# A change to a kernel

A Trainium2 kernel in raw Bass. Each change is traced through the code before it is run; then its result is given, and at the end why.

## The inputs

From the reference program:

~~~python
kernel_name = 'mk_cond_seq_d2_seqx_r2_886ad0'
~~~

The reference program's inputs, by name, type and shape:

~~~text
x: float32 [8, 512, 512]
cond_2048: float32 [8, 1024]
mask_BxS_ik0: int32 [8, 512]
mask_BxSx1_fk1: float32 [8, 512, 1]
L0_cond_norm_scale: float32 [512]
L0_cond_norm_bias: float32 [512]
L0_cond_Wq: float32 [512, 512]
L0_cond_bq: float32 [512]
L0_cond_Wk: float32 [512, 512]
L0_cond_bk: float32 [512]
L0_cond_Wv: float32 [512, 512]
L0_cond_bv: float32 [512]
L0_cond_film_emb_W: float32 [1024, 1024]
L0_cond_film_emb_b: float32 [1024]
L0_cond_film_norm_scale: float32 [512]
L0_cond_film_norm_bias: float32 [512]
L0_cond_film_out_W: float32 [512, 512]
L0_cond_film_out_b: float32 [512]
L1_cond_ln_w: float32 [512]
L1_cond_ln_b: float32 [512]
L1_cond_Wq: float32 [512, 512]
L1_cond_bq: float32 [512]
L1_cond_Wk: float32 [512, 512]
L1_cond_bk: float32 [512]
L1_cond_Wv: float32 [512, 512]
L1_cond_bv: float32 [512]
L1_cond_W_emb: float32 [1024, 1024]
L1_cond_b_emb: float32 [1024]
L1_cond_ln2_w: float32 [512]
L1_cond_ln2_b: float32 [512]
L1_cond_W_out: float32 [512, 512]
L1_cond_b_out: float32 [512]
~~~

## The kernel

This version passes the check below. Parts that the changes do not touch are left out, as marked.

~~~python
from contextlib import ExitStack
import concourse.bass as bass
from concourse import mybir
F32 = mybir.dt.float32
F32R = mybir.dt.float32r
I32 = mybir.dt.int32
ALU = mybir.AluOpType
ACT = mybir.ActivationFunctionType
AX_X = mybir.AxisListType.X
P = 128
BATCHES, SEQ, DIM, EMB = 8, 512, 512, 1024
TILES = SEQ // P
CHUNKS = DIM // P
EMB_CHUNKS = EMB // P
LAYERS = 2
HEADS = (16, 8)
ITERS = LAYERS * BATCHES
EPS = 1e-5
MASKED_0 = -1e30
MASKED_1 = -1e6
Q, K, V, O = range(4)
# ... lines 22 to 31 stand in the diff
QUAD = 32
BLOCKS = DIM // QUAD
GROUP = 256
PARAMS = (4 + 2) * CHUNKS
LN_SCALE, LN_BIAS, FILM_SCALE, FILM_BIAS, FILM_EMB_BIAS = (r * CHUNKS for r in range(5))
def build_program(nc, a, out):
    with ExitStack() as ctx:
        def sb(name, shape, dt=F32):
            return ctx.enter_context(nc.sbuf_tensor(name, shape, dt))
        def sem(name):
            return ctx.enter_context(nc.semaphore(name))
        x_mid = nc.dram_tensor("x_between_layers", [BATCHES, SEQ, DIM], F32).ap()
        def rows(ap, b):
            return ap[b, :, :].rearrange("(p t) d -> p t d", t=TILES) if isinstance(b, int) else \
                ap[bass.ds(b, 1), :, :].rearrange("a (p t) d -> (a p) t d", t=TILES)
        source = (a["x"], x_mid)
        target = (x_mid, out)
        params = sb("params", [P, LAYERS, PARAMS])
        k_mask = sb("k_mask", [P, ITERS, TILES])
        v_mask = sb("v_mask", [P, ITERS, TILES])
# ... lines 52 to 55 left out
        film_sums = sb("film_sums", [P, 2 * CHUNKS, BATCHES])
        mask_top = sb("mask_top", [P, BATCHES])
        minus_half = sb("minus_half", [P, TILES])
        w_high = [sb(f"w_high_{n}", [P, CHUNKS, DIM], F32R) for n in "qkvo"]
        w_low = [sb(f"w_low_{n}", [P, CHUNKS, DIM], F32R) for n in "qkvo"]
        xT_high = sb("xT_high", [P, CHUNKS, SEQ], F32R)
# ... lines 62 to 68 stand in the diff
        y = sb("y", [P, TILES, DIM])
        x_in = sb("x_in", [P, TILES, DIM])
        x_res = sb("x_res", [P, TILES, DIM])
        xT = sb("xT", [P, 2, SEQ])
        gate = sb("gate", [P, 2, SEQ])
        k_max = sb("k_max", [P, DIM])
        k_turned = sb("k_turned", [P, BLOCKS, QUAD])
        k_shift_rows = sb("k_shift_rows", [P, DIM])
# ... lines 77 to 83 stand in the diff
        x_moments = sb("x_moments", [P, TILES, 2])
        x_var = sb("x_var", [P, TILES])
        x_rstd = sb("x_rstd", [P, TILES])
# ... lines 87 to 95 left out
        y_moments = sb("y_moments", [P, TILES, 2])
# ... lines 97 to 103 stand in the diff
        psum_w = ctx.enter_context(nc.psum_tensor("psum_w", [P, 2, DIM], F32))
        psum_k = ctx.enter_context(nc.psum_tensor("psum_k", [P, TILES, DIM], F32))
        quads = psum_k[:, :, :].rearrange("p a (b n) -> p (a b) n", n=GROUP)
        def head_view(tile, layer, extra=0):
            n = DIM // HEADS[layer] + extra
            return tile[:, 0:CHUNKS * n].rearrange("p (g n) -> p g n", n=n)
        def v_of(layer):
            n = DIM // HEADS[layer] + SUMS
# ... lines 112 to 136 stand in the diff
            sem("xT_psum"), sem("xT_ready"), sem("xT_high_ready"), sem("xT_low_ready"))
        k_psum, k_max_done, k_max_turned, k_top_step, bias_k_loaded = (
            sem("k_psum"), sem("k_max_done"), sem("k_max_turned"), sem("k_top_step"), sem("bias_k_loaded"))
# ... lines 140 to 142 left out
        q_psum, q_biased, q_max_done, q_shifted, q_exp_ready = (
            sem("q_psum"), sem("q_biased"), sem("q_max_done"), sem("q_shifted"), sem("q_exp_ready"))
# ... lines 145 to 150 left out
        yT_psum, gate_ready, g_high_ready, g_low_ready = (
            sem("yT_psum"), sem("gate_ready"), sem("g_high_ready"), sem("g_low_ready"))
# ... lines 153 to 155 left out
        table_loaded = sem("table_loaded")
        minus_half_ready, att_zeros_ready = sem("minus_half_ready"), sem("att_zeros_ready")
        waits_passed = sem("waits_passed")
        MASK_STEPS = 6
# ... lines 160 to 171 stand in the diff
        def run_iterations(eng, iteration, output_stage):
            for layer in range(LAYERS):
                first, last = layer * BATCHES, layer * BATCHES + BATCHES - 1
                iteration(layer, first, first > 0, True)
                with eng.Fori(first + 1, last) as i:
# ... lines 177 to 184 stand in the diff
            return (xT_high, xT_low) if fixed(j, ITERS - 1) else (gT_high, gT_low)
        LAST_0, FIRST_1 = BATCHES - 1, BATCHES
        @block.sync
        def _(sp):
            def key(layer, name):
# ... lines 190 to 234 stand in the diff
                         a["mask_BxSx1_fk1"].rearrange("b (p t) o -> p b (t o)", t=TILES)).then_inc(masks_loaded, 16)
            load_raw(1)
            load_bias(0, Q, bias_q[:, :], bias_q_loaded)
# ... lines 238 to 240 left out
            for layer in range(LAYERS):
                for quad in range(P // QUAD):
# ... lines 243 to 252 stand in the diff
                if with_next:
                    sp.wait_ge(xT_psum, CHUNKS * (i + 1))
                    load_x(i + 1, 1 if fixed(i, LAST_0) else layer)
                else:
                    sp.wait_ge(xT_psum, CHUNKS * ITERS)
                    sp.dma_start(x_in[:, :, :], rows(source[layer], i - BATCHES * layer)).then_inc(last_res_loaded, 16)
                if fixed(i, 0):
# ... lines 260 to 266 stand in the diff
                        load_raw(n)
                    sp.wait_ge(q_biased, TILES * BATCHES)
                    load_bias(1, Q, bias_q[:, :], bias_q_loaded)
# ... lines 270 to 291 left out
        def _(pe):
            def split_products(tiles, high, low, w, done, before=None):
                for c in range(CHUNKS):
                    if before is not None:
                        before(c)
                    for t, bank in tiles:
# ... lines 298 to 301 left out
                        if c == CHUNKS - 1:
                            mm.then_inc(done, 1)
            def project(tiles, m, done, before=None):
                split_products(tiles, xT_high, xT_low, m, done, before)
# ... lines 306 to 343 stand in the diff
                    pe.wait_ge(yn_ready, TILES * (j + 1))
                if c < 2:
                    pe.wait_ge(xT_ready, CHUNKS * (min(j + 2, ITERS) if isinstance(j, int) else j + 2) - 1 + c)
# ... lines 347 to 362 left out
            def output_stage(layer, j):
                turn_y(j, 2)
                turn_y(j, 3)
# ... lines 366 to 375 stand in the diff
                    mm = pe.transpose(condition_psum[:, c, :],
# ... lines 377 to 388 stand in the diff
                    pe.wait_ge(xT_low_ready, CHUNKS * i + c + 1)
# ... lines 390 to 403 left out
                def v_projection(t):
                    if t >= 2:
                        pe.wait_ge(v_ready, TILES * i + t - 1)
                    elif t == 1 and fixed(i, 0):
                        pe.wait_ge(emb_cols_ready, 2)
                    project([(t, psum_w[:, t % 2, :])], V, v_psum)
# ... lines 410 to 425 stand in the diff
                    if t < 2:
                        pe.wait_ge(v_ready, TILES * i + t + 3)
# ... lines 428 to 435 stand in the diff
                for g in range(CHUNKS):
                    for t in range(TILES):
                        for h in range(P // width):
                            of_head, at = slice(h * width, (h + 1) * width), g * P + h * width
                            mm = pe.matmul(att_psum_of(layer)[of_head, g, :], k_exp[:, t, at:at + width],
# ... lines 441 to 462 stand in the diff
                        mm = pe.transpose(psum_t[:, t % 2, c, :], q[:, t, c * P:(c + 1) * P], ident[:, :])
                    mm.then_inc(qT_psum, 1)
                def attend(t):
# ... lines 466 to 470 left out
                    for g in range(CHUNKS):
                        mm = pe.matmul(y_psum_of(t)[:, g, 0:BCOLS], qT[:, t, g, :], att_of[layer][:, g, :],
                                       start=True, stop=True)
                    mm.then_inc(y_psum, 1)
# ... lines 475 to 495 stand in the diff
                    if with_output:
# ... lines 497 to 505 stand in the diff
                    out_projection(out_layer, i - 1, 1)
# ... lines 507 to 511 left out
        @block.vector
# ... lines 513 to 523 stand in the diff
                    dve.bn_aggr(x_moments[:, t, :], x_stats[:, t, :]).then_inc(x_moments_done, 1)
            def next_xn(i):
                dve.wait_ge(x_scale_done, 2 * (i + 1))
                dve.wait_ge(x_moments_done, TILES * (i + 1))
                for t in range(TILES):
                    dve.tensor_scalar(x_in[:, t, :], x_in[:, t, :], x_moments[:, t, 0:1], x_rstd[:, t:t + 1],
# ... lines 530 to 538 stand in the diff
                    split_weight(layer, n, c)
            def split_first_x(c):
# ... lines 541 to 569 stand in the diff
                split_first_x(c - 1)
# ... lines 571 to 575 left out
            dve.tensor_scalar(v_mask[:, m0, :], masked_in[:, :, :], 1.0, None, ALU.not_equal).then_inc(masks_step, 1)
            dve.tensor_scalar(sum_mask[:, m0, :], masked_in[:, :, :], 1.0, None, ALU.not_equal).then_inc(masks_step, 1)
            dve.tensor_scalar(k_mask[:, m1, :], v_mask[:, m1, :], -1.0, 1.0, ALU.mult, ALU.add).then_inc(masks_step, 1)
# ... lines 579 to 588 stand in the diff
                shift = film_shift[:, at, :].rearrange("p b c -> p c b")
# ... lines 590 to 607 stand in the diff
                dve.transpose(k_turned[:, :, :].rearrange("p b r -> p (b r)"), k_max[:, :]).then_inc(k_max_turned, 1)
            def k_shift_of(i, layer):
                of_quad, other_half, of_half, other_quad, of_all, shift = (k_top[:, n, :] for n in range(6))
# ... lines 611 to 651 left out
            def output_stage(layer, j):
                split_gate(j, 2)
                split_gate(j, 3)
# ... lines 655 to 661 stand in the diff
                att = att_of[layer]
                if with_output:
                    normalise_y(i - 1)
                for t in range(TILES):
# ... lines 666 to 671 left out
                    else:
                        dve.wait_ge(k_max_done, TILES * i + t)
                        dve.scalar_tensor_tensor(out=k_max[:, :], in0=psum_k[:, t, :], scalar=mask,
# ... lines 675 to 686 stand in the diff
                if with_output:
                    split_gate(i - 1, 1)
                k_shift_of(i, layer)
# ... lines 690 to 701 stand in the diff
                    next_x(i + 1)
                for t in range(TILES):
                    dve.wait_ge(q_psum, TILES * i + t + 1)
                    dve.tensor_tensor(q[:, t, :], psum_w[:, t % 2, :], bias_q[:, :], ALU.add)\
                       .then_inc(q_biased, 1)
# ... lines 707 to 715 stand in the diff
                def of_row(col):
                    return col.unsqueeze(2).to_broadcast([P, CHUNKS, width])
                if fixed(i, layer * BATCHES):
# ... lines 719 to 734 left out
                else:
# ... lines 736 to 738 left out
                    for h in range(P // width):
                        of_head = slice(h * width, (h + 1) * width)
                        mm = dve.transpose(att[of_head, :, of_head], att_first[of_head])
# ... lines 742 to 755 stand in the diff
                    add_residual(i - 1, 2)
                for t in range(TILES):
                    if t == 2 and with_output and with_next:
# ... lines 759 to 774 left out
                if not with_next:
# ... lines 776 to 780 left out
# ... lines 781 to 787 stand in the diff
                    split_weights(1, 3)
            run_iterations(dve, iteration, output_stage)
        @block.scalar
# ... lines 791 to 808 stand in the diff
                    act.copy(xT_high[:, c, :], xT[:, c % 2, :]).then_inc(xT_high_ready, 1)
            def preload_silu():
# ... lines 811 to 819 stand in the diff
            split_weights(0, 2)
# ... lines 821 to 876 left out
        def _(pool):
            def scale_of(moments, var, rstd, count, done, i):
                wait_apart(pool, count, TILES * (i + 1))
# ... lines 880 to 885 stand in the diff
                    pool.tensor_tensor(xT_low[:, c, :], xT[:, c % 2, :], xT_high[:, c, :], ALU.subtract)\
                        .then_inc(xT_low_ready, 1)
            pool.memset(ident[:, :], 0.0).then_inc(consts_step, 1)
            pool.memset(emb_cols[:, :, :], 0.0).then_inc(emb_cols_ready, 1)
# ... lines 890 to 897 stand in the diff
                steps = [(att_of[layer][:, :, :], 0.0)]
                for h in range(P // width):
                    at = slice(h * width, (h + 1) * width)
# ... lines 901 to 944 left out
PARAM_NAMES = (
    ("L0_cond_norm_scale", "L0_cond_norm_bias", "L0_cond_film_norm_scale", "L0_cond_film_norm_bias",
     "L0_cond_film_emb_b"),
    ("L1_cond_ln_w", "L1_cond_ln_b", "L1_cond_ln2_w", "L1_cond_ln2_b", "L1_cond_b_emb"),
)
def kernel(**inputs):
    import numpy as np
    import concourse.bacc as bacc
# ... lines 953 to 958 stand in the diff
        value = np.ascontiguousarray(value)
        arrays[f"in_{name}"] = value
        aps[name] = nc.dram_tensor(f"in_{name}", value.shape, mybir.dt.from_np(value.dtype),
# ... lines 962 to 966 left out
~~~

## The check

Each version is built for the chip and then run in the instruction-level simulator with its race detector on. The run must end, and the outputs must be finite and agree with the reference within bounds. A version can fail by a data race, a semaphore race, a deadlock, NaN or inf, wrong values, a read of memory that it has not written, or a refusal by the build. The simulator fills memory that was never written with NaN and refuses most reads of bytes that still belong to an earlier tile.

## Change 1, to the kernel above

~~~diff
--- before.py
+++ after.py
@@ -22,10 +22,10 @@
 SPLIT_ORDER = (K, V, Q, O)
 FILM_PARTS = 4
 GROUP_COLS = P // CHUNKS
-RAW_PARTS = ([("weights", 0, m) for m in (K, V, Q)] + [("film", 0, n) for n in range(FILM_PARTS)]
-             + [("weights", 0, O)] + [("film", 1, n) for n in range(FILM_PARTS)]
-             + [("weights", 1, m) for m in SPLIT_ORDER])
-RAW_BEFORE_0, RAW_IN_0, RAW_IN_LAST_0 = 3, 10, 15
+RAW_PARTS = ([("weights", 0, m) for m in (K, V, Q)] + [("film", n, p) for n in range(LAYERS) for p in range(FILM_PARTS)]
+             + [("weights", 0, O)] + [("weights", 1, m) for m in SPLIT_ORDER])
+RAW_SLOTS = 3
+RAW_BEFORE_0, RAW_IN_0, RAW_IN_LAST_0 = 3, 14, 15
 SUMS = 2
 VCOLS = HEADS[0] * (DIM // HEADS[0] + SUMS)
 BCOLS = P + 4
@@ -62,7 +62,7 @@
         xT_low = sb("xT_low", [P, CHUNKS, SEQ], F32R)
         gT_high = sb("gT_high", [P, CHUNKS, SEQ], F32R)
         gT_low = sb("gT_low", [P, CHUNKS, SEQ], F32R)
-        raw = sb("raw_weights", [P, 2 * CHUNKS, DIM])
+        raw = sb("raw_weights", [P, RAW_SLOTS * CHUNKS, DIM])
         k_exp = sb("k_exp", [P, TILES, DIM])
         q = sb("q", [P, TILES, DIM])
         qT = sb("qT", [P, TILES, CHUNKS, P])
@@ -77,7 +77,6 @@
         bias_q = sb("bias_q", [P, DIM])
         bias_o = sb("bias_o", [P, DIM])
         bias_v = sb("bias_v", [P, CHUNKS * P // 2])
-        param_in = sb("param_in", [PARAMS, LAYERS, P])
         ident = sb("ident", [P, P])
         table_scratch = sb("table_scratch", [P, 2])
         x_stats = sb("x_stats", [P, TILES, 6])
@@ -97,7 +96,10 @@
         y_var = sb("y_var", [P, TILES])
         y_rstd = sb("y_rstd", [P, TILES])
         emb_cols = sb("emb_cols", [P, EMB_CHUNKS, GROUP_COLS])
-        group_sum = sb("group_sum", [P, BATCHES])
+        ones = sb("ones", [BATCHES, P])
+        last_masks = sb("last_masks", [P, BATCHES])
+        mask_diag = sb("mask_diag", [BATCHES, BATCHES])
+        mask_most = sb("mask_most", [BATCHES, 1])
         emb = gate[0:BATCHES, :, :].rearrange("p a n -> p (a n)")
         film_rows = gate[:, :, :].rearrange("p a n -> p (a n)")
         psum_t = ctx.enter_context(nc.psum_tensor("psum_t", [P, 2, CHUNKS, P], F32))
@@ -112,25 +114,24 @@
             return v[:, :, 0:HEADS[layer] * n].rearrange("p t (h n) -> p t h n", n=n)
         def att_psum_of(layer):
             return head_view(psum_k[:, 0, :], layer, SUMS)
-        film_rows_psum = psum_t[:, 1, :, :].rearrange("p c n -> p (c n)")
-        film_psum = psum_t[:, 1, :, :].rearrange("p a (c b) -> p (a c) b", b=BATCHES)[:, 0:2 * CHUNKS, :]
+        masks_turned_psum = psum_t[0:BATCHES, 1, 0, :]
+        masks_spread_psum = psum_t[:, 1, 1, 0:BATCHES]
         condition_psum = psum_w[:, 1, P:P + EMB_CHUNKS * BATCHES].rearrange("p (c b) -> p c b", b=BATCHES)
         def y_psum_of(t):
             at = CHUNKS * (t % 2)
             return quads[:, at:at + CHUNKS, :]
-        params_loaded = [sem("params_loaded_0"), sem("params_loaded_1")]
-        params_turned, params_ready = sem("params_turned"), sem("params_ready")
+        params_loaded = sem("params_loaded")
         masks_loaded, consts_step, masks_step = sem("masks_loaded"), sem("consts_step"), sem("masks_step")
         emb_loaded, emb_silu, emb_turned, emb_cols_ready = (
             sem("emb_loaded"), sem("emb_silu"), sem("emb_turned"), sem("emb_cols_ready"))
-        film_used, film_copied, film_turned, film_step, group_sum_ready = (
-            sem("film_used"), sem("film_copied"), sem("film_turned"), sem("film_step"), sem("group_sum_ready"))
-        raw_loaded = [sem("raw_loaded_0"), sem("raw_loaded_1")]
-        mask_rows_loaded, mask_top_step = [sem("mask_rows_loaded_0"), sem("mask_rows_loaded_1")], sem("mask_top_step")
+        film_used, film_copied, film_turned, film_added, film_step = (
+            sem("film_used"), sem("film_copied"), sem("film_turned"), sem("film_added"), sem("film_step"))
+        raw_loaded = [sem(f"raw_loaded_{n}") for n in range(RAW_SLOTS)]
+        masks_turned, masks_spread, mask_top_step = sem("masks_turned"), sem("masks_spread"), sem("mask_top_step")
         bias_q_loaded, bias_v_loaded, bias_o_loaded = (
             sem("bias_q_loaded"), sem("bias_v_loaded"), sem("bias_o_loaded"))
         w_high_ready, w_low_ready = sem("w_high_ready"), sem("w_low_ready")
-        x_tile_loaded = [sem(f"x_tile_loaded_{t}") for t in range(TILES)]
+        x_half_loaded, first_scale_done = [sem("x_half_loaded_0"), sem("x_half_loaded_1")], sem("first_scale_done")
         x_loaded, x_stats_done, x_moments_done, x_scale_done, xn_ready = (
             sem("x_loaded"), sem("x_stats_done"), sem("x_moments_done"), sem("x_scale_done"), sem("xn_ready"))
         xT_psum, xT_ready, xT_high_ready, xT_low_ready = (
@@ -160,12 +161,20 @@
         ATT_ZERO_PIECES = sum(1 + h // CHUNKS for h in HEADS)
         ATT_STEPS = 4
         K_TOP_STEPS = 11
-        FILM_STEPS = 6
+        FILM_STEPS = 5
+        MOST_STEPS = 3
+        def fixed(i, value):
+            return isinstance(i, int) and i == value
+        X_HALVES = (slice(0, TILES // 2), slice(TILES // 2, TILES))
+        def x_bank(i, c):
+            if fixed(i, 0) and c >= 2 or fixed(i, 1):
+                return psum_w[:, c % 2, :].rearrange("p (t n) -> p t n", n=P)
+            return psum_t[:, c % 2, :, :]
         block = ctx.enter_context(nc.Block())
-        def film_slot(layer, part):
-            n = RAW_PARTS.index(("film", layer, part))
-            return raw[:, n % 2 * CHUNKS:(n % 2 + 1) * CHUNKS, :], raw_loaded[n % 2], 16 * (n // 2 + 1)
-        mask_rows = [m[:, :, :] for m in (y, x_res)]
+        def raw_slot(part):
+            n = RAW_PARTS.index(part)
+            at = n % RAW_SLOTS * CHUNKS
+            return raw[:, at:at + CHUNKS, :], raw_loaded[n % RAW_SLOTS], 16 * (n // RAW_SLOTS + 1)
         def wait_apart(eng, semaphore, value):
             eng.wait_ge(semaphore, value)
             eng.sem_inc(waits_passed, 1)
@@ -177,8 +186,6 @@
                     iteration(layer, i, True, True)
                 iteration(layer, last, True, last + 1 < ITERS)
             output_stage(LAYERS - 1, ITERS - 1)
-        def fixed(i, value):
-            return isinstance(i, int) and i == value
         def residual_of(j):
             return x_in if fixed(j, ITERS - 1) else x_res
         def gated_of(j):
@@ -190,45 +197,37 @@
                 return a[("L0_cond_", "L1_cond_")[layer] + name]
             def load_raw(n):
                 kind, layer, part = RAW_PARTS[n]
-                if n >= 2:
-                    kind_before = RAW_PARTS[n - 2][0]
-                    used = sum(p[0] == kind_before for p in RAW_PARTS[:n - 1])
+                slot, loaded, _ = raw_slot(RAW_PARTS[n])
+                if n >= RAW_SLOTS:
+                    kind_before = RAW_PARTS[n - RAW_SLOTS][0]
+                    used = sum(p[0] == kind_before for p in RAW_PARTS[:n - RAW_SLOTS + 1])
                     if kind_before == "film":
                         sp.wait_ge(film_used, used)
                     else:
                         sp.wait_ge(w_low_ready, CHUNKS * used)
-                slot = raw[:, n % 2 * CHUNKS:(n % 2 + 1) * CHUNKS, :]
                 if kind == "film":
                     weights = key(layer, ("film_emb_W", "W_emb")[layer])[
                         part % 2 * EMB // 2:(part % 2 + 1) * EMB // 2, part // 2 * DIM:(part // 2 + 1) * DIM]
                 else:
                     weights = key(layer, NAMES[layer][part])
-                sp.dma_start(slot, weights.rearrange("(c p) n -> p c n", p=P)).then_inc(raw_loaded[n % 2], 16)
+                sp.dma_start(slot, weights.rearrange("(c p) n -> p c n", p=P)).then_inc(loaded, 16)
             def load_x(i, layer):
                 if layer:
                     sp.wait_ge(stored, 16 * (i - BATCHES + 1))
                 sp.dma_start(x_in[:, :, :], rows(source[layer], i - BATCHES * layer)).then_inc(x_loaded, 16)
             def load_bias(layer, m, to, loaded):
                 sp.dma_start(to, key(layer, BIAS_NAMES[layer][m]).partition_broadcast(P)).then_inc(loaded, 16)
-            def load_params(layer):
-                at = 0
-                for name in PARAM_NAMES[layer]:
-                    n = a[name].shape[0] // P
-                    sp.dma_start(param_in[at:at + n, layer, :], a[name].rearrange("(c p) -> c p", p=P))\
-                      .then_inc(params_loaded[layer], 16)
-                    at += n
             def load_bias_v(layer):
                 width = DIM // HEADS[layer]
                 row = key(layer, BIAS_NAMES[layer][V]).rearrange("(g a n) -> a g n", g=CHUNKS, n=width)
                 for a_head in range(P // width):
                     sp.dma_start(head_view(bias_v, layer)[a_head * width:(a_head + 1) * width, :, :],
                                  row[a_head].partition_broadcast(width)).then_inc(bias_v_loaded, 16)
-            for t in range(TILES):
-                sp.dma_start(x_in[:, t, :], rows(source[0], 0)[:, t, :]).then_inc(x_tile_loaded[t], 16)
+            for half, tiles in enumerate(X_HALVES):
+                sp.dma_start(x_in[:, tiles, :], rows(source[0], 0)[:, tiles, :]).then_inc(x_half_loaded[half], 16)
             load_raw(0)
-            load_params(0)
+            sp.dma_start(params[:, :, :].rearrange("p l n -> p (l n)"), a["params"]).then_inc(params_loaded, 16)
             sp.dma_start(emb, a["cond_2048"]).then_inc(emb_loaded, 16)
-            load_params(1)
             sp.dma_start(masked_in[:, :, :], a["mask_BxS_ik0"].rearrange("b (p t) -> p b t", t=TILES))\
               .then_inc(masks_loaded, 16)
             sp.dma_start(v_mask[:, BATCHES:ITERS, :],
@@ -243,10 +242,6 @@
                     sp.dma_start(bias_k[quad * QUAD:(quad + 1) * QUAD, layer, :],
                                  key(layer, BIAS_NAMES[layer][K]))\
                       .then_inc(bias_k_loaded, 16)
-            half = BATCHES // 2
-            for n in range(2):
-                sp.dma_start(mask_rows[n], a["mask_BxSx1_fk1"][n * half:(n + 1) * half, :, 0].partition_broadcast(P))\
-                  .then_inc(mask_rows_loaded[n], 16)
             def iteration(layer, i, with_output, with_next):
                 if fixed(i, FIRST_1):
                     load_raw(RAW_IN_LAST_0)
@@ -260,7 +255,6 @@
                     for n in range(RAW_BEFORE_0, RAW_IN_0):
                         load_raw(n)
                 if with_output:
-                    sp.wait_ge(mask_top_step, 2)
                     load_residual(0 if fixed(i, FIRST_1) else layer, i - 1)
                 if fixed(i, LAST_0):
                     for n in range(RAW_IN_0, RAW_IN_LAST_0):
@@ -306,38 +300,46 @@
             def weights_split(layer, n):
                 pe.wait_ge(w_high_ready, CHUNKS * (4 * layer + n + 1))
                 pe.wait_ge(w_low_ready, CHUNKS * (4 * layer + n + 1))
-            def film_part(layer, part):
-                slot, loaded, count = film_slot(layer, part)
-                if part == 0:
-                    if layer:
-                        pe.wait_ge(gate_ready, CHUNKS * LAST_0)
-                    else:
-                        pe.wait_ge(xT_ready, CHUNKS)
-                    pe.wait_ge(emb_cols_ready, 2)
-                if part == 2:
-                    pe.wait_ge(film_copied, 2 * layer + 1)
+            def film_part(n):
+                layer, part, half = n // FILM_PARTS, n % FILM_PARTS, n // 2
+                slot, loaded, count = raw_slot(("film", layer, part))
+                if half >= 2:
+                    pe.wait_ge(film_added, half - 1)
+                elif half:
+                    pe.wait_ge(mask_top_step, MOST_STEPS + 1)
+                pe.wait_ge(emb_cols_ready, 2)
                 pe.wait_ge(loaded, count)
                 for c in range(CHUNKS):
                     group = slice(c * GROUP_COLS, (c + 1) * GROUP_COLS)
-                    mm = pe.matmul(film_rows_psum[group, :], emb_cols[:, part % 2 * CHUNKS + c, :], slot[:, c, :],
+                    mm = pe.matmul(psum_t[group, half % 2, :, :].rearrange("p c n -> p (c n)"),
+                                   emb_cols[:, part % 2 * CHUNKS + c, :], slot[:, c, :],
                                    start=part % 2 == 0, stop=part % 2 == 1)
                 mm.then_inc(film_used, 1)
-            def turn_film(layer):
-                pe.wait_ge(film_copied, 2 * layer + 2)
-                pe.wait_ge(group_sum_ready, 1)
-                for c in range(2 * CHUNKS):
-                    mm = pe.matmul(film_psum[:, c, :], film_rows[:, c * P:(c + 1) * P], group_sum[:, :],
-                                   start=True, stop=True)
+            def turn_film(half):
+                pe.wait_ge(film_copied, half + 1)
+                for c in range(CHUNKS):
+                    mm = pe.transpose(psum_t[:, half % 2, c, :], film_rows[:, half % 2 * DIM + c * P:half % 2 * DIM + (c + 1) * P],
+                                      ident[:, :])
                 mm.then_inc(film_turned, 1)
+            def turn_masks():
+                pe.wait_ge(mask_top_step, 1)
+                pe.wait_ge(xT_ready, 2)
+                pe.transpose(masks_turned_psum, last_masks[:, :], ident[:, :]).then_inc(masks_turned, 1)
+            def spread_masks():
+                pe.wait_ge(mask_top_step, MOST_STEPS)
+                pe.wait_ge(consts_step, 3)
+                pe.matmul(masks_spread_psum, ones[:, :], mask_diag[:, :], start=True, stop=True).then_inc(masks_spread, 1)
             def turn_x(i, c):
                 if c == 0:
                     pe.wait_ge(xn_ready, TILES * (i + 1))
                 if c >= 2:
                     pe.wait_ge(xT_ready, CHUNKS * i + c - 1)
-                elif not fixed(i, 0):
+                elif fixed(i, 1):
+                    pe.wait_ge(q_biased, c + 3)
+                else:
                     pe.wait_ge(qT_ready, TILES * (i - 1) + c + 3)
                 for t in range(TILES):
-                    mm = pe.transpose(psum_t[:, c % 2, t, :], x_in[:, t, c * P:(c + 1) * P], ident[:, :])
+                    mm = pe.transpose(x_bank(i, c)[:, t, :], x_in[:, t, c * P:(c + 1) * P], ident[:, :])
                 mm.then_inc(xT_psum, 1)
             def turn_y(j, c):
                 if c == 0:
@@ -366,10 +368,13 @@
                 out_projection(layer, j, 0, 1)
                 out_projection(layer, j, 2)
                 out_projection(layer, j, 3)
-            def turn_params(layer):
-                pe.wait_ge(params_loaded[layer], 16 * len(PARAM_NAMES[layer]))
-                pe.transpose(psum_w[:, layer, 0:PARAMS], param_in[:, layer, :], ident[0:PARAMS, 0:PARAMS])\
-                  .then_inc(params_turned, 1)
+            def turn_first_x():
+                for t in range(TILES):
+                    pe.wait_ge(xn_ready, t + 1)
+                    for c in range(CHUNKS):
+                        mm = pe.transpose(x_bank(0, c)[:, t, :], x_in[:, t, c * P:(c + 1) * P], ident[:, :])
+                        if t == TILES - 1:
+                            mm.then_inc(xT_psum, 1)
             def turn_condition():
                 pe.wait_ge(emb_silu, 1)
                 for c in range(EMB_CHUNKS):
@@ -377,12 +382,10 @@
                                       emb[:, c * P:(c + 1) * P], ident[0:BATCHES, 0:BATCHES])
                 mm.then_inc(emb_turned, 1)
             pe.wait_ge(consts_step, 2)
-            turn_params(0)
-            for c in range(CHUNKS):
-                turn_x(0, c)
+            turn_first_x()
             def iteration(layer, i, with_output, with_next):
-                with_film, layer_film = fixed(i, 0) or fixed(i, LAST_0), int(fixed(i, LAST_0))
                 width = DIM // HEADS[layer]
+                first = fixed(i, 0)
                 def k_ready(c):
                     if fixed(i, 0):
                         pe.wait_ge(w_low_ready, c + 1)
@@ -410,16 +413,22 @@
                 if fixed(i, layer * BATCHES):
                     weights_split(layer, 1)
                 if fixed(i, 0):
-                    turn_params(1)
                     turn_condition()
-                    pe.wait_ge(params_ready, 1)
+                    turn_masks()
                 if with_output:
                     turn_y(i - 1, 2)
                     turn_y(i - 1, 3)
                 v_projection(0)
+                if first:
+                    spread_masks()
+                    film_part(0)
                 v_projection(1)
+                if first:
+                    film_part(1)
                 v_projection(2)
                 v_projection(3)
+                if first:
+                    film_part(2)
                 if fixed(i, layer * BATCHES):
                     weights_split(layer, 2)
                 for t in range(TILES):
@@ -428,8 +437,10 @@
                     else:
                         pe.wait_ge(q_biased, TILES * i + t - 1)
                     project([(t, psum_w[:, t % 2, :])], Q, q_psum)
-                    if with_film and t % 2 == 0:
-                        film_part(layer_film, t // 2)
+                    if first and t % 2 == 0:
+                        turn_film(t // 2)
+                    if first:
+                        film_part(t + 3)
                 pe.wait_ge(k_exp_ready, TILES * (i + 1))
                 pe.wait_ge(v_ready, TILES * (i + 1))
                 pe.wait_ge(v_masks_ready, 2 * (i + 1))
@@ -441,22 +452,20 @@
                                            v_of(layer)[:, t, g * (P // width) + h, :],
                                            start=(t == 0), stop=(t == TILES - 1))
                 mm.then_inc(att_done, 1)
-                if with_film:
-                    film_part(layer_film, 2)
+                if first:
+                    film_part(7)
                 def turn_q(t):
                     pe.wait_ge(q_exp_ready, TILES * i + t + 1)
                     if t == 0:
                         if with_output:
                             pe.wait_ge(gate_ready, CHUNKS * (i - 1) + 3)
                         else:
-                            pe.wait_ge(xT_ready, CHUNKS * i + 3)
+                            pe.wait_ge(film_added, 3)
                     elif t == 1:
-                        if with_film:
-                            pe.wait_ge(film_step, FILM_STEPS * layer_film + 1)
-                        elif with_output:
+                        if with_output:
                             pe.wait_ge(gate_ready, CHUNKS * i)
                         else:
-                            pe.wait_ge(xT_ready, CHUNKS * i + 4)
+                            pe.wait_ge(film_added, 4)
                     else:
                         pe.wait_ge(qT_ready, TILES * i + t - 1)
                     for c in range(CHUNKS):
@@ -475,21 +484,24 @@
                 out_layer = 0 if fixed(i, FIRST_1) else layer
                 if with_output:
                     out_projection(out_layer, i - 1, 0)
-                if with_film:
-                    film_part(layer_film, 3)
+                if first:
+                    turn_film(2)
                 if with_output and with_next:
                     out_projection(out_layer, i - 1, 1)
-                if with_film:
-                    turn_film(layer_film)
                 turn_q(0)
+                if first:
+                    turn_film(3)
                 turn_q(1)
                 if with_output and with_next:
                     out_projection(out_layer, i - 1, 2)
+                if first:
+                    turn_x(1, 0)
+                    turn_x(1, 1)
                 turn_q(2)
                 turn_q(3)
-                if with_next and not with_output:
-                    turn_x(i + 1, 0)
-                    turn_x(i + 1, 1)
+                if first:
+                    turn_x(1, 2)
+                    turn_x(1, 3)
                 attend(0)
                 attend(1)
                 if with_next:
@@ -497,9 +509,9 @@
                         turn_x(i + 1, 0)
                         turn_x(i + 1, 1)
                         out_projection(out_layer, i - 1, 3)
-                    turn_x(i + 1, 2)
+                        turn_x(i + 1, 2)
                 attend(2)
-                if with_next:
+                if with_next and with_output:
                     turn_x(i + 1, 3)
                 attend(3)
                 if not with_next:
@@ -513,11 +525,8 @@
         def _(dve):
             m0, m1 = slice(0, BATCHES), slice(BATCHES, ITERS)
             def next_x(i):
-                if not fixed(i, 0):
-                    dve.wait_ge(x_loaded, 16 * i)
-                for t in range(TILES):
-                    if fixed(i, 0):
-                        dve.wait_ge(x_tile_loaded[t], 16)
+                dve.wait_ge(x_loaded, 16 * i)
+                for t in range(TILES):
                     dve.bn_stats(x_stats[:, t, :], x_in[:, t, :]).then_inc(x_stats_done, 1)
                 for t in range(TILES):
                     wait_apart(dve, x_stats_done, TILES * i + t + 1)
@@ -530,9 +539,9 @@
                                       ALU.subtract, ALU.mult).then_inc(xn_ready, 1)
             def split_weight(layer, n, c):
                 m = SPLIT_ORDER[n]
-                slot = RAW_PARTS.index(("weights", layer, m)) % 2
+                slot = raw_slot(("weights", layer, m))[0]
                 dve.wait_ge(w_high_ready, CHUNKS * (4 * layer + n) + c + 1)
-                dve.tensor_tensor(w_low[m][:, c, :], raw[:, slot * CHUNKS + c, :], w_high[m][:, c, :], ALU.subtract)\
+                dve.tensor_tensor(w_low[m][:, c, :], slot[:, c, :], w_high[m][:, c, :], ALU.subtract)\
                    .then_inc(w_low_ready, 1)
             def split_weights(layer, n):
                 for c in range(CHUNKS):
@@ -541,29 +550,44 @@
                 dve.wait_ge(xT_high_ready, c + 1)
                 dve.tensor_tensor(xT_low[:, c, :], xT[:, c % 2, :], xT_high[:, c, :], ALU.subtract)\
                    .then_inc(xT_low_ready, 1)
-            def copy_params(layer):
-                dve.wait_ge(params_turned, layer + 1)
-                dve.tensor_copy(params[:, layer, :], psum_w[:, layer, 0:PARAMS]).then_inc(params_ready, 1)
-            def greatest_masks(n):
-                half = BATCHES // 2
-                dve.wait_ge(mask_rows_loaded[n], 16)
-                dve.tensor_reduce(mask_top[:, n * half:(n + 1) * half], mask_rows[n], AX_X, ALU.max)\
+            def first_x_stats(half):
+                dve.wait_ge(x_half_loaded[half], 16)
+                of_half = range(TILES)[X_HALVES[half]]
+                for t in of_half:
+                    dve.bn_stats(x_stats[:, t, :], x_in[:, t, :]).then_inc(x_stats_done, 1)
+                for t in of_half:
+                    dve.wait_ge(x_stats_done, t + 1)
+                    dve.bn_aggr(x_moments[:, t, :], x_stats[:, t, :]).then_inc(x_moments_done, 1)
+            def first_xn(half):
+                if half:
+                    dve.wait_ge(x_scale_done, 2)
+                else:
+                    dve.wait_ge(first_scale_done, 2)
+                for t in range(TILES)[X_HALVES[half]]:
+                    dve.tensor_scalar(x_in[:, t, :], x_in[:, t, :], x_moments[:, t, 0:1], x_rstd[:, t:t + 1],
+                                      ALU.subtract, ALU.mult).then_inc(xn_ready, 1)
+            def greatest_masks():
+                dve.wait_ge(masks_turned, 1)
+                dve.tensor_reduce(mask_most[:, :], masks_turned_psum, AX_X, ALU.max).then_inc(mask_top_step, 1)
+                dve.wait_ge(mask_top_step, 2)
+                dve.tensor_scalar(mask_diag[:, :], ident[0:BATCHES, 0:BATCHES], mask_most[:, 0:1], None, ALU.mult)\
                    .then_inc(mask_top_step, 1)
             def relative_mask():
-                dve.wait_ge(mask_top_step, 2)
-                dve.tensor_scalar(mask_top[:, :], mask_top[:, :], -1.0, 1.0, ALU.mult, ALU.add)\
+                dve.wait_ge(masks_spread, 1)
+                dve.tensor_scalar(mask_top[:, :], masks_spread_psum, -1.0, 1.0, ALU.mult, ALU.add)\
                    .then_inc(mask_top_step, 1)
-                dve.wait_ge(mask_top_step, 3)
+                dve.wait_ge(mask_top_step, 4)
                 dve.tensor_scalar(mask_top[:, :], mask_top[:, :], MASKED_1, None, ALU.mult).then_inc(mask_top_step, 1)
-                dve.wait_ge(mask_top_step, 4)
+                dve.wait_ge(mask_top_step, 5)
                 dve.tensor_tensor(k_mask[:, m1, :], k_mask[:, m1, :],
                                   mask_top[:, :].unsqueeze(2).to_broadcast([P, BATCHES, TILES]), ALU.subtract)\
                    .then_inc(mask_top_step, 1)
             dve.memset(table_scratch[:, :], 0.0).then_inc(table_loaded, 1)
             dve.memset(minus_half[:, :], -0.5).then_inc(minus_half_ready, 1)
-            next_x(0)
-            next_xn(0)
-            copy_params(0)
+            first_x_stats(0)
+            first_x_stats(1)
+            first_xn(0)
+            first_xn(1)
             split_weight(0, 0, 0)
             for c in range(1, CHUNKS):
                 split_weight(0, 0, c)
@@ -579,10 +603,17 @@
             dve.wait_ge(masks_step, 5)
             dve.tensor_scalar(k_mask[:, m1, :], k_mask[:, m1, :], MASKED_1, None, ALU.mult).then_inc(masks_step, 1)
             dve.wait_ge(masks_step, MASK_STEPS)
+            dve.tensor_reduce(last_masks[:, :], v_mask[:, m1, :], AX_X, ALU.max).then_inc(mask_top_step, 1)
             split_weights(0, 1)
-            def copy_film_rows(layer, half):
-                dve.wait_ge(film_used, FILM_PARTS * layer + 2 * half + 2)
-                dve.tensor_copy(film_rows[:, half * DIM:(half + 1) * DIM], film_rows_psum).then_inc(film_copied, 1)
+            def copy_film_rows(half):
+                dve.wait_ge(film_used, 2 * half + 2)
+                dve.tensor_copy(film_rows[:, half % 2 * DIM:(half % 2 + 1) * DIM],
+                                psum_t[:, half % 2, :, :].rearrange("p c n -> p (c n)")).then_inc(film_copied, 1)
+            def add_film_groups(half):
+                dve.wait_ge(film_turned, half + 1)
+                at = half % 2 * CHUNKS
+                turned = psum_t[:, half % 2, :, :].rearrange("p c (a b) -> p c b a", a=CHUNKS)[:, :, 0:BATCHES, :]
+                dve.tensor_reduce(film_sums[:, at:at + CHUNKS, :], turned, AX_X, ALU.add).then_inc(film_added, 1)
             def film(layer):
                 at = slice(layer * BATCHES, (layer + 1) * BATCHES)
                 scale = film_scale[:, at, :].rearrange("p b c -> p c b")
@@ -590,18 +621,16 @@
                 def param(r):
                     return params[:, layer, r:r + CHUNKS].unsqueeze(2).to_broadcast([P, CHUNKS, BATCHES])
                 steps = FILM_STEPS * layer
-                dve.wait_ge(film_turned, layer + 1)
-                dve.tensor_copy(film_sums[:, :, :], film_psum).then_inc(film_step, 1)
+                dve.wait_ge(film_added, 2 * layer + 2)
+                dve.tensor_tensor(scale, film_sums[:, 0:CHUNKS, :], param(FILM_EMB_BIAS), ALU.add).then_inc(film_step, 1)
                 dve.wait_ge(film_step, steps + 1)
-                dve.tensor_tensor(scale, film_sums[:, 0:CHUNKS, :], param(FILM_EMB_BIAS), ALU.add).then_inc(film_step, 1)
-                dve.wait_ge(film_step, steps + 2)
                 dve.scalar_tensor_tensor(out=shift, in0=scale, scalar=1.0, in1=param(FILM_BIAS),
                                          op0=ALU.add, op1=ALU.mult).then_inc(film_step, 1)
-                dve.wait_ge(film_step, steps + 3)
+                dve.wait_ge(film_step, steps + 2)
                 dve.scalar_tensor_tensor(out=scale, in0=scale, scalar=1.0, in1=param(FILM_SCALE),
                                          op0=ALU.add, op1=ALU.mult).then_inc(film_step, 1)
                 dve.tensor_tensor(shift, shift, film_sums[:, CHUNKS:2 * CHUNKS, :], ALU.add).then_inc(film_step, 1)
-                dve.wait_ge(film_step, steps + 5)
+                dve.wait_ge(film_step, steps + 4)
                 dve.tensor_tensor(shift, shift, param(FILM_EMB_BIAS + CHUNKS), ALU.add).then_inc(film_step, 1)
             def turn_k_max(i):
                 dve.wait_ge(k_max_done, TILES * (i + 1))
@@ -655,7 +684,7 @@
                 for t in range(TILES):
                     add_residual(j, t)
             def iteration(layer, i, with_output, with_next):
-                with_film, layer_film = fixed(i, 0) or fixed(i, LAST_0), int(fixed(i, LAST_0))
+                first = fixed(i, 0)
                 heads = HEADS[layer]
                 per_group = heads // CHUNKS
                 width = DIM // heads
@@ -675,12 +704,10 @@
                                                  in1=k_max[:, :], op0=ALU.add, op1=ALU.max).then_inc(k_max_done, 1)
                 if fixed(i, 0):
                     dve.wait_ge(emb_turned, 1)
-                    copy_params(1)
                     dve.wait_ge(emb_cols_ready, 1)
                     dve.tensor_copy(emb_cols[:, :, 0:BATCHES], condition_psum).then_inc(emb_cols_ready, 1)
                     dve.wait_ge(consts_step, 2)
-                    dve.tensor_reduce(group_sum[:, :], ident[:, :].rearrange("p (c n) -> p n c", c=CHUNKS)[:, 0:BATCHES, :],
-                                      AX_X, ALU.add).then_inc(group_sum_ready, 1)
+                    greatest_masks()
                 if with_output:
                     split_gate(i - 1, 0)
                 turn_k_max(i)
@@ -690,12 +717,14 @@
                 if with_output:
                     split_gate(i - 1, 2)
                     split_gate(i - 1, 3)
-                if fixed(i, 0):
-                    greatest_masks(0)
+                if first:
+                    relative_mask()
                 dve.wait_ge(k_shift_rows_ready, i + 1)
                 for t in range(TILES):
                     dve.tensor_tensor(k_exp[:, t, :], psum_k[:, t, :], k_shift_rows[:, :], ALU.add)\
                        .then_inc(k_shifted, 1)
+                if first:
+                    copy_film_rows(0)
                 if fixed(i, layer * BATCHES):
                     dve.wait_ge(bias_q_loaded, 16 * (layer + 1))
                 if with_next:
@@ -707,9 +736,14 @@
                     dve.wait_ge(q_biased, TILES * i + t + 1)
                     dve.tensor_reduce(q_max[:, t, 0:heads], q[:, t, :].rearrange("p (h e) -> p h e", e=width),
                                       AX_X, ALU.max).then_inc(q_max_done, 1)
-                if with_film:
-                    copy_film_rows(layer_film, 0)
-                if with_next:
+                    if first and t == 0:
+                        add_film_groups(0)
+                        copy_film_rows(1)
+                        next_xn(1)
+                    if first and t == 2:
+                        add_film_groups(1)
+                        copy_film_rows(2)
+                if with_next and not first:
                     next_xn(i + 1)
                 dve.wait_ge(att_done, i + 1)
                 att_sum, weighted = att_psum_of(layer), head_view(k_turned[:, :, :].rearrange("p b r -> p (b r)"), layer)
@@ -742,14 +776,13 @@
                     mm.then_inc(att_ready, 1)
                 if with_output:
                     add_residual(i - 1, 0)
-                if with_film:
-                    copy_film_rows(layer_film, 1)
+                if first:
+                    add_film_groups(2)
+                    copy_film_rows(3)
+                    film(0)
+                    add_film_groups(3)
                 if with_output and with_next:
                     add_residual(i - 1, 1)
-                if with_film:
-                    film(layer_film)
-                if fixed(i, 0):
-                    greatest_masks(1)
                 if fixed(i, LAST_0):
                     split_weights(1, 0)
                 if with_output and with_next:
@@ -781,7 +814,7 @@
                     add_residual(i - 1, 3)
                 if fixed(i, 0):
                     split_weights(0, 3)
-                    relative_mask()
+                    film(1)
                 if fixed(i, LAST_0):
                     split_weights(1, 1)
                 if fixed(i, FIRST_1):
@@ -791,18 +824,21 @@
         def _(act):
             def split_weights(layer, n):
                 m = SPLIT_ORDER[n]
-                at = RAW_PARTS.index(("weights", layer, m))
-                act.wait_ge(raw_loaded[at % 2], 16 * (at // 2 + 1))
+                slot, loaded, count = raw_slot(("weights", layer, m))
+                act.wait_ge(loaded, count)
                 if layer:
                     act.wait_ge({K: k_psum, V: v_psum, Q: q_psum, O: o_psum}[m], TILES * BATCHES)
                 for c in range(CHUNKS):
-                    act.copy(w_high[m][:, c, :], raw[:, at % 2 * CHUNKS + c, :]).then_inc(w_high_ready, 1)
-            def scale_x(i, layer):
+                    act.copy(w_high[m][:, c, :], slot[:, c, :]).then_inc(w_high_ready, 1)
+            def scale_x(i, layer, between=None):
                 for c in range(CHUNKS):
+                    if between is not None:
+                        between(c)
                     act.wait_ge(xT_psum, CHUNKS * i + c + 1)
                     if c >= 2:
                         act.wait_ge(xT_low_ready, CHUNKS * i + c - 1)
-                    act.activation(xT[:, c % 2, :], psum_t[:, c % 2, :, :].rearrange("p t s -> p (t s)"),
+                    bank = x_bank(i, c)
+                    act.activation(xT[:, c % 2, :], bank.rearrange("p t s -> p (t s)"),
                                    ACT.Identity, scale=params[:, layer, LN_SCALE + c:LN_SCALE + c + 1],
                                    bias=params[:, layer, LN_BIAS + c:LN_BIAS + c + 1]).then_inc(xT_ready, 1)
                     act.wait_ge(xT_ready, CHUNKS * i + c + 1)
@@ -811,9 +847,14 @@
                 act.activation(table_scratch[:, 1:2], table_scratch[:, 0:1], ACT.Silu).then_inc(table_loaded, 1)
             act.wait_ge(table_loaded, 1)
             preload_silu()
-            split_weights(0, 0)
-            act.wait_ge(params_ready, 1)
-            scale_x(0, 0)
+            def first_weights(c):
+                if c == 0:
+                    act.wait_ge(raw_loaded[0], 16)
+                for n in {0: (0, 1, 2), 1: (3,)}.get(c, ()):
+                    act.copy(w_high[K][:, n, :], raw[:, n, :]).then_inc(w_high_ready, 1)
+                if c == 0:
+                    act.wait_ge(params_loaded, 16)
+            scale_x(0, 0, first_weights)
             act.wait_ge(emb_loaded, 16)
             act.activation(emb, emb, ACT.Silu).then_inc(emb_silu, 1)
             split_weights(0, 1)
@@ -880,6 +921,13 @@
                 pool.tensor_scalar(var[:, :], moments[:, :, 1], EPS, None, ALU.add).then_inc(done, 1)
                 pool.wait_ge(done, 2 * i + 1)
                 pool.tensor_tensor(rstd[:, :], var[:, :], minus_half[:, :], ALU.pow).then_inc(done, 1)
+            def first_scale(half):
+                of_half, done = X_HALVES[half], x_scale_done if half else first_scale_done
+                pool.wait_ge(x_moments_done, 2 * half + 2)
+                pool.tensor_scalar(x_var[:, of_half], x_moments[:, of_half, 1], EPS, None, ALU.add).then_inc(done, 1)
+                pool.wait_ge(done, 1)
+                pool.tensor_tensor(x_rstd[:, of_half], x_var[:, of_half], minus_half[:, of_half], ALU.pow)\
+                    .then_inc(done, 1)
             def split_x(i):
                 for c in range(CHUNKS):
                     pool.wait_ge(xT_high_ready, CHUNKS * i + c + 1)
@@ -890,8 +938,10 @@
             pool.wait_ge(consts_step, 1)
             pool.affine_select(out=ident[:, :], in_=ident[:, :], compare_op=ALU.not_equal, fill=1.0,
                                base=0, pattern=[[-1, P]], channel_multiplier=1).then_inc(consts_step, 1)
+            pool.memset(ones[:, :], 1.0).then_inc(consts_step, 1)
             pool.wait_ge(minus_half_ready, 1)
-            scale_of(x_moments, x_var, x_rstd, x_moments_done, x_scale_done, 0)
+            first_scale(0)
+            first_scale(1)
             pieces = 0
             for layer in range(LAYERS):
                 width = DIM // HEADS[layer]
@@ -953,6 +1003,8 @@
     from concourse.bass_utils import run_bass_kernel_spmd
     nc = bacc.Bacc("TRN2", target_bir_lowering=False, num_devices=1)
     arrays, aps = {}, {}
+    columns = [np.asarray(inputs.pop(name)).reshape(-1, P).T for names in PARAM_NAMES for name in names]
+    inputs["params"] = np.concatenate(columns, axis=1)
     for name, value in inputs.items():
         if name in ("L0_cond_bk", "L1_cond_bk"):
             value = np.asarray(value).reshape(BLOCKS, QUAD).T
~~~

### Trace

1. The hunks in order.
- Constants: `RAW_PARTS` becomes K, V, Q of layer 0 (0-2), eight film parts (3-10), O of layer 0 (11), four weights of layer 1 (12-15). `RAW_SLOTS = 3`, `RAW_IN_0 = 14`.
- Buffers: `raw` grows from 8 to 12 chunks of 512 fp32; `param_in` and `group_sum` go; `ones`, `last_masks`, `mask_diag`, `mask_most` arrive.
- PSUM views `masks_turned_psum` and `masks_spread_psum` lie in bank 1 of `psum_t`. Semaphores are renamed; `film_added`, `first_scale_done` and `x_half_loaded` are new.
- `x_bank` sends some x turns to `psum_w`.
- Sync: `load_raw` on three slots, x in halves, one params load, mask row loads removed.
- Tensor: `film_part(n)`, `turn_film(half)`, mask turn and spread, `turn_first_x`, a new iteration 0.
- Vector: split first statistics, mask maxima, film sums, `next_xn(1)` inside the q loop.
- Scalar: `first_weights` inside `scale_x`. Pool: `ones`, `first_scale`. Host: `params` array.

2. Space. `raw` gains 4*512*4 = 8192 bytes per partition. `param_in` returns LAYERS*P*4 = 1024 and `group_sum` 32; the new tiles take 512 + 32 + 32 + 4 = 580. Net growth is about 7.5 KiB. Printed big tiles: w_high and w_low 8*8192 = 65536; xT_high, xT_low, gT_high, gT_low 32768; raw 24576; k_exp, q, qT 24576; y, x_in, x_res 24576; xT and gate 8192; k_max, k_turned, k_shift_rows 6144; bias_q, bias_o, bias_v 5120. That is 191488, or 187 KiB. `v`, at most about 4*VCOLS*4 = 4*544*4 = 8704, gives 200192. Attention tiles, `masked_in` and others are on lines left out, so the total cannot be formed against about 208 KiB.

3. Raw slots. Part 3 goes to slot 0 after part 0 (weights): `used` counts weights in parts 0..0 = 1, wait `w_low_ready` >= 4. Part 4: 8. Part 5: 12. Part 6 replaces part 3: film count in 0..3 = 1. Part 10 replaces 7: 5. Part 11 replaces 8: 6. Part 12 replaces 9: 7. Part 13 replaces 10: 8. Part 14 replaces 11 (O): weights in 0..11 = 4, wait 16. Part 15 replaces 12: 5, wait 20. Split order K, V, Q, O matches the counts. Do the four splits of layer 1 wait on the right loads? `raw_slot` gives part 12 slot 0, 16*5; part 13 slot 1, 16*5; part 14 slot 2, 16*5; part 15 slot 0, 16*6. Consistent.

4. Could sync block itself? Initially `load_raw` runs for 0, 1 and, in an unshown line, presumably 2. Parts 3-13 load in iteration 0 after the `xT_psum` >= 4 wait and `load_x(1)`. Parts 6-10 wait for film parts that the tensor engine runs in iteration 0; part 13 needs film_used 8. After it, sync waits `q_biased` for later biases only in LAST_0, so film progress does not depend on sync past part 13 except through loads already queued: `bias_q` and others are issued before the iterations. O's split in iteration 0 waits part 11, needing film_used 6. No cycle there. `load_x(1)` rewrites `x_in` after `xT_psum` >= 4, and `turn_first_x` increments that four times, each on the last tile.

5. `turn_first_x` order. With t outer, `x_bank(0, c)` gives banks psum_t 0, 1 and psum_w 0, 1. Four increments on t = 3, one per c. A transpose uses a start flag per 128 columns of a bank; each overwrites and nothing accumulates. Scalar reads bank c after `xT_psum` >= c+1, while other c banks are written: different banks. Later writers of `psum_w`: K goes to `psum_k`; `turn_condition` writes psum_w bank 1 from column 128, after K products, whose c = 3 pass needs xT 3 high, hence the scale read of bank 3 is done. V tile 0 in psum_w 0 comes after the same.

6. First scale. Vector: stats 0, 1 with `x_stats_done` waits of t+1; then tiles 2, 3. `wait_ge(x_stats_done, t+1)` on in-order vector increments is exact enough. Pool `first_scale(0)` waits moments 2, posts `first_scale_done` 1 and 2. `first_scale(1)` posts `x_scale_done` 1, 2. `next_xn(1)` waits `x_scale_done` >= 4 and general `scale_of(1)` waits `2*i+1` = 3. Totals match. `first_xn(0)` waits `first_scale_done` 2, `first_xn(1)` waits `x_scale_done` 2. `x_moments_done` ends at 4. Readers of tiles 2, 3 in-place wait on vector order through the moments chain. Good.

7. `first_weights`. c = 0 copies chunks 0-2, c = 1 copies chunk 3: K's part 0 in `raw[:, 0..3]`, four `w_high_ready` increments. Vector `split_weight(0,0,0)` then c = 1..3 interleaved with `split_first_x(c-1)`. At c = 3 of the weight split, vector waits `w_high_ready` 4, posted by scalar at its c = 1, before any `xT_low_ready` wait (c >= 2). For c = 2 scalar waits `xT_low_ready` 1, posted by vector after `split_weight(0,0,1)`. No cycle. `params` is waited at c = 0 on `params_loaded`; host concatenation gives `[P, 2*24]`, whose columns per layer are scale 4, bias 4, film scale 4, film bias 4, emb bias 8 = 24 = PARAMS. Vector `film` reads `params` after scalar's `xT_ready` chain through the tensor engine's transposes, so the load is covered.

8. Masks. `last_masks` reads `v_mask[:, m1]` after MASK_STEPS and posts `mask_top_step` 1; `[P, 8, 4]` reduces on X to `[P, 8]`. Is v_mask half 1 raw? It is loaded directly and k_mask is derived from it; same mask maxima. PE transposes `[P,8]` to `[8,P]` in psum_t bank 1 after `xT_ready` >= 2. `greatest_masks` reads it, step 2, then `mask_diag`, step 3. The matmul `ones[8,128].T @ diag[8,8]` gives `[128, 8]`; `consts_step` >= 3 covers `ones`. `relative_mask` reads it with steps 4, 5, 6. `film_part(2)` waits `MOST_STEPS + 1` = 4, right after the PSUM read. Is fp32 memset of `ones` on pool legal? It writes SBUF.

9. Does vector reach `relative_mask` before being blocked on tensor work that waits for it? `spread_masks` waits step 3 and follows `v_projection(0)`; vector posts step 3 in `greatest_masks` before `turn_k_max`. `turn_masks` is before V. `film_part(2)` follows `v_projection(3)`, waiting step 4. Vector runs `relative_mask` before `k_shift_rows_ready`, needing only `masks_spread`. V evacuation signals `v_ready`, whose writers are left out; the vector path to `relative_mask` includes `turn_k_max` and `k_shift_of`, which need K products, transposes and loads only as far as printed.

10. Film schedule on the tensor engine in iteration 0: parts 0, 1 (psum_t bank 0), part 2 (bank 1), Q tile 0, `turn_film(0)`, part 3, Q tile 1, part 4, Q tile 2, `turn_film(1)`, part 5, Q tile 3, part 6, attention, part 7. Part 0 writes bank 0 with no wait of its own: the scale read of bank 0 finished, since K used xT. Part 4 is half 2 and waits `film_added` >= 1. Vector: after `copy_film_rows(0)` and the q loop at t = 0: bias, max, `add_film_groups(0)`, `copy_film_rows(1)` (film_used 4 = part 3), `next_xn(1)`. Then Q tile 1's bias. Q tile 2 waits `q_biased` >= 1 (t-1 = 1), already posted. Part 4 needs film_added 1: vector posts it once `turn_film(0)` has run. Part 6 (half 3) waits `film_added` 2, posted at vector t = 2 after `turn_film(1)`. `turn_film(1)` needs film_copied 2. Then `copy_film_rows(2)` needs film_used 6, parts 4, 5: issued before Q tile 3. Part 7 has wait 2, satisfied. Loads, by their number in `RAW_PARTS`: part 6 needs film_used 1, and so on; part 7 film_used 2. No cycle.

11. Does the start flag keep film groups right? Each `film_part` writes four 32-partition quadrants, one per chunk, with `start` on even parts. By the Trainium skill's PSUM page, the bits clear per bank and written quadrant, so quadrant groups are independent. `emb_cols` has 32 columns, the last 24 zero, so all 32 rows of each quadrant are written and `film_rows` is finite. Transposing gives column `a*32 + b`, and `"p c (a b) -> p c b a"` with `[0:8]` sums over a. Correct: part parity picks chunks of EMB, part//2 picks the column half.

12. `film_rows` lives in `gate`, as does `emb` in rows 0-7. `copy_film_rows(0)` writes gate half 0 after `film_used` 2, whose part waits `emb_cols_ready` 2, after the turn of `emb`. `copy_film_rows(2)` overwrites half 0: `turn_film(0)` read is done through `film_turned` 1. `copy_film_rows(3)` follows `add_film_groups(2)`; half 1 was read by `turn_film(1)`, covered by film_turned 2. The gate's first output write comes in iteration 1, after `yT_psum`, which follows turn_film(3) in tensor order.

13. `turn_q(0)` uses bank 0 and waits `film_added` 3; `turn_film(2)` precedes. `turn_q(0)` is followed by `turn_film(3)`, needing film_copied 4. Vector: `add_film_groups(2)`, `copy_film_rows(3)` (film_used 8, part 7 done), `film(0)`, `add_film_groups(3)`. `film(0)` waits `film_added` >= 4? The code is `2 * layer + 2` = 2 for layer 0. Good. It reads `film_sums` before `add_film_groups(3)` overwrites columns 4-7. But half 2 writes columns 0-3.

14. That raises the question whether `film_sums` of layer 0 survives. `add_film_groups(2)` has at = 2 % 2 * 4 = 0: it writes `film_sums[:, 0:4, :]`, layer 1's scale sums, before `film(0)` runs. `film(0)` then does `dve.tensor_tensor(scale, film_sums[:, 0:CHUNKS, :], ...)` and reads layer 1's sums as layer 0's scale. `film_sums` is declared `[P, 2 * CHUNKS, BATCHES]`, with no layer axis, and no hunk alters it. In vector order: half 0 at t = 0, half 1 at t = 2, then `add_film_groups(2)`, `copy_film_rows(3)`, `film(0)`, `add_film_groups(3)`. So film(0) mixes layer 1's scale with layer 0's shift. `film(1)` later reads halves 2 and 3 correctly.

15. Is the scale first formed elsewhere? The only writer of `scale` shown is `film`, and its first step reads `film_sums` columns 0-3. Layer 0's film scale is therefore computed from `W_emb` of layer 1 with layer 0's bias, for all eight batches. Would the race detector object? The write precedes the read on the vector queue, but the same-engine pair needs a semaphore: by the Trainium skill's VectorE page, the drain does not make a same-engine read safe. `film(0)` waits only `film_added` >= 2, though between the write of half 2 and the read stands `wait_ge(film_used, 8)`.

16. Does that wait cover it? Part 7 is issued after attention products and waits `film_added` >= half - 1 = 2 only, so it does not follow half 2's increment. Thus `add_film_groups(2)` (film_added 3) writing columns 0-3 and the `film(0)` read of them have no completion wait between them; `copy_film_rows(3)` stands between as one vector instruction. Elsewhere the code waits after each dependent write: `wait_ge(film_step, steps + 1)` and so on. So the read is a read-after-write unordered by any semaphore, in every schedule. For half 3 and `film(1)`, the wait is `film_added` >= 4, properly covered.

17. Remaining places, briefly. `turn_x(1, 0)` in psum_w bank 0 waits `q_biased` 3, bank 1 waits 4; `next_xn(1)` precedes. `turn_x(1, 2)` waits `xT_ready` 5. Attention output for tile 0 goes to `psum_k`; `out_projection` is absent in iteration 0. No further fault is met earlier.

18. Weighing. One misplaced pair, `add_film_groups(2)` ahead of `film(0)` on a buffer without a layer axis, is certain. Its values are wrong on every schedule, and the same pair is also a same-engine read-after-write with only `film_added` >= 2 waited on. The race detector reports during the run, before outputs are compared, so the unordered access comes first; wrong values are the alternative if the detector accepts vector program order there. The forecast is a data race on `film_sums`, with wrong values next.

Verdict before the run: it fails with a data race (chance of passing: 4 in 100).

### Result

The version failed with a data race.

~~~text
RaceCondition: Single-core race (core 0)
READ(film_sums) without proper synchronization with prior op WRITE(film_sums) which is DVE instruction #99, but this READ is only synchronized with DVE instructions through #94.
Prior Instruction I-2717 : DVE TensorReduce wait:S[film_turned]>=3 out=[dt.float32@film_sums_set:[[64, 128], [1, 32]]] in=[dt.float32@psum_t_set:[[1024, 128], [128, 4], [1, 8], [32, 4]]] op=AluOpType.add axis=AxisListType.X  update:S[film_added]++1
Current Instruction I-2721 : DVE TensorTensor wait:S[film_added]>=2 out=[dt.float32@film_scale_set:[[64, 128], [1, 4], [4, 8]]] in=[dt.float32@film_sums_set:[[64, 128], [1, 32]], dt.float32@params_set+16:[[48, 128], [1, 4], [0, 8]]] op=AluOpType.add  update:S[film_step]++1
~~~

## Trying a fix

Steps 14 to 16 found it: DVE write #99 (`film_turned` >= 3) is `add_film_groups(2)`, and the read with `film_added` >= 2, synchronized through #94, is the first step of `film(0)`. Layer 0 must use its scale sums before half 2 replaces them, so `film(0)` goes first.

~~~diff
--- before.py
+++ after.py
@@ -778,7 +778,7 @@
                     add_residual(i - 1, 0)
                 if first:
+                    film(0)
                     add_film_groups(2)
                     copy_film_rows(3)
-                    film(0)
                     add_film_groups(3)
                 if with_output and with_next:
~~~

With `film(0)` first, `film_added` >= 2 covers halves 0 and 1, and its wait for `film_step` >= 4 completes every read of `film_sums` before half 2 writes. No count or space changes, and `film(0)` needs nothing from the tensor engine beyond the sums already added. The remaining risk is a fault hidden behind this one, likely in the early x turns of iteration 1 or in left-out waits on the film steps. Chance of passing: 82 in 100.

The patched version passed the check.

The pass confirms the cause and the order. The patched version was not run on a chip. It cures the fault: `film(0)` reads both sums of layer 0 before half 2 replaces the scale sums. The whole change is kept, but an overlap goes: the film steps no longer stand between `copy_film_rows(3)` and `add_film_groups(3)`, and now come before the `film_added` 3 that `turn_q(0)` waits for. No other printed place needs mending.

## Why change 1 failed

The rule that decides the case is the race detector's, as its message shows: a vector-engine read after a vector-engine write of the same bytes needs a wait or an explicit drain between them. To order the read, the wait must cover the last write of the bytes it reads; `film_added` >= 2 does not cover the write of `add_film_groups(2)`, whose increment is the third. Before the change, layer 0's film ran in iteration 0 and layer 1's in `LAST_0`, each copying its sums and waiting `film_step` >= `steps + 1` before reading them.

A chip would be harmed (not run): `copy_film_rows(3)` stands between the write and the read, and that page says one intervening DVE op removes the stale read, so layer 0's scale would be built from layer 1's sums.

The trace in hindsight. The forecast was right, by the real cause, which steps 14 to 16 found. Step 13 closed the count of `film(0)` with "Good"; the number 2 is what the code gives, but it does not cover the write of half 2, as steps 15 and 16 then found.

Step 10's "with no wait of its own" holds only for bank 0: `film_part(0)` has no wait that guards the bank, but it does wait `emb_cols_ready` 2 and `loaded`. That does not touch the finding.

Step 4's "presumably 2" was a guess, and step 9's path through `k_shift_of` and step 2's space total rest on left-out lines. The patched version keeps everything except the position of `film(0)`, so its pass settles the doubts on space, slots and deadlock for the check.

To carry over. When work for two layers is merged into one iteration over a buffer with no layer axis, check that each consumer is issued before the next layer's producer rewrites its columns, and that its wait count covers the last write of the bytes it reads.
